# A change to a kernel

A Trainium2 kernel in raw Bass. Each change is traced through the code before it is run; then its result is given, and at the end why.

## The inputs

From the reference program:

~~~python
kernel_name = 'mk_adj_resnorm_d2_adj_r2_282e44'
~~~

The reference program's inputs, by name, type and shape:

~~~text
x: float32 [8, 1024, 128]
adj: float32 [1024, 1024]
L0_gnn_W1: float32 [128, 256]
L0_gnn_W2: float32 [256, 512]
L0_gnn_W3: float32 [512, 128]
L1_gnn_Wg0: float32 [128, 128]
L1_gnn_bg0: float32 [128]
L1_gnn_Wg1: float32 [128, 128]
L1_gnn_bg1: float32 [128]
L1_gnn_Wih: float32 [4, 512, 128]
L1_gnn_Whh: float32 [4, 512, 128]
L1_gnn_bih: float32 [4, 512]
L1_gnn_bhh: float32 [4, 512]
~~~

## The kernel

This version passes the check below. Parts that the changes do not touch are left out, as marked.

~~~python
from collections import namedtuple
from contextlib import ExitStack
import numpy as np
import concourse.bass as bass
import concourse.mybir as mybir
F32 = mybir.dt.float32
F32R = mybir.dt.float32r
I32 = mybir.dt.int32
ALU = mybir.AluOpType
ACT = mybir.ActivationFunctionType
P = 128
BANK = 512
BANKS = 8
HI, LO = 0, 1
EPS = 1e-5
LN_STEPS = 2 + 2 + 4 + 3
SKIPS = 4
GI, GF, GG, GO = range(4)
BLOCKS, RUNS = 4, 12
RUN, PITCH = 86, 88
PER_BLOCK = RUNS // BLOCKS
OPEN_BLOCK = PER_BLOCK * RUN
def node_order(n):
    return np.arange(n).reshape(n // BLOCKS, BLOCKS).T.reshape(n)
def build(nc, x, adj_t, w1, w2, w3, wg0, bg0, wg1, bg1, wih_t, whh_t, bih, bhh, out):
    B, N, F = x.shape[0], P * x.shape[2], x.shape[3]
    H1, H2 = w1.shape[1], w2.shape[1]
    MT = N // P
    HALVES = N // BANK
    K2, K3 = H1 // P, H2 // P
    PAIRS = B // 2
# ... lines 32 to 34 left out
    with ctx:
        base = (nc.sbuf_base + 63) // 64 * 64
        top = [base]
        def place(nbytes):
            at = top[0]
            top[0] += (nbytes + 63) // 64 * 64
            return at
        def sb(name, shape, dt, at=None):
            size = 4 * int(np.prod(shape[1:]))
            return nc.alloc_sbuf_tensor_at(name, shape, dt, offset=place(size) if at is None else at)
        KB = 1024
# ... lines 46 to 49 left out
        xb = sb("xb", [P, B, MT, F], F32, xb_at)
# ... lines 51 to 76 left out
        WIDE, NARROW = BANK + 2, 4 * RUN
        lstm_end = [r3_at]
        def lstm(name, shape, dt):
            at = lstm_end[0]
            lstm_end[0] += (4 * int(np.prod(shape[1:])) + 63) // 64 * 64
            return sb(name, shape, dt, at)
# ... lines 83 to 99 left out
        OUT_BEFORE_LATE = 4
# ... lines 101 to 113 left out
        NORMS = 3 * MT
        stats = sb("stats", [P, NORMS, 6], F32)
        mv = sb("mv", [P, NORMS, 2], F32)
        took_wait = sb("took_wait", [P, 2], F32)
        newton = sb("newton", [P, 3, NORMS], F32)
        assert top[0] <= nc.sbuf_usable_end
        ps = ctx.enter_context(nc.psum_tensor("ps", [P, BANKS, BANK], F32))
        def sem(name):
            return ctx.enter_context(nc.semaphore(name))
# ... lines 123 to 132 left out
        ln_step = sem("ln_step")
# ... lines 134 to 140 left out
        acc_step = sem("acc_step")
        acc_hi, acc_lo = sem("acc_hi"), sem("acc_lo")
        sum_mm, sum_hi, sum_lo = sem("sum_mm"), sem("sum_hi"), sem("sum_lo")
        bias_mm, bias_set = sem("bias_mm"), sem("bias_set")
        bias_add = sem("bias_add")
        lw_hi, lw_lo = sem("lw_hi"), sem("lw_lo")
        gate_mm = sem("gate_mm")
        gate_act = sem("gate_act")
        cell_done = sem("cell_done")
        tanh_done = sem("tanh_done")
        h_done = sem("h_done")
        runs_set = sem("runs_set")
        fin_mm = sem("fin_mm")
        fin_add = sem("fin_add")
        shift_set = sem("shift_set")
        out_ready = sem("out_ready")
        open_set = sem("open_set")
        out_early, out_done = sem("out_early"), sem("out_done")
        out_part = [sem("out_part0"), sem("out_part1"), sem("out_part2")]
        rows_done = [sem("rows_done0"), sem("rows_done1")]
        A1, P1, A2, P2, P3, A3 = HALVES, MT * H1 // BANK, HALVES * K2, HALVES * K3, 2 * HALVES, MT // 2
        A_MM = A1 + P1 + A2 + P2 + P3
        A_LO = A_MM + 1
        A_MM_PAIR, A_LO_PAIR = 2 * A_MM + A3, 2 * A_LO + A3
        A_HI = A_LO - HALVES
        A_HI_PAIR = 2 * A_HI
        PRE = ["adj0 left", "x0 first", "adj0 right", "x1 first", "x0 rest", "adj1 left", "adj1 right",
               "adj2 left", "adj2 right", "x1 rest", "adj3 left", "adj3 right", "adj4", "adj5", "adj6", "w1", "adj7",
               "w2 w3"]
        X_FIRST, HALVED = 2, 4
        A_PRE = len(PRE) - 1
        def prepared(name):
            return PRE.index(name) + 1
        H2_UNIT, S3_UNIT, TURNED = 0, 1, 2
        TAIL_UNITS = ([(H2_UNIT, 0, g) for g in range(K3)] + [(H2_UNIT, 1, 0), (H2_UNIT, 1, 1), (S3_UNIT, 0, 0), (H2_UNIT, 1, 2), (H2_UNIT, 1, 3),
                      (TURNED, 0, 0), (S3_UNIT, 1, 0), (TURNED, 1, 0)])
        assert K3 == 4 and len(TAIL_UNITS) == P2 + P3
        def tail_unit(j, *unit):
            return j * A_MM + A1 + P1 + A2 + TAIL_UNITS.index(unit)
        assert A_MM_PAIR % BANKS == 0
        def a_lo_of(q):
            if q < 0:
                return a_lo_of(q + A_MM_PAIR) - A_LO_PAIR
            if q >= 2 * A_MM:
                return 2 * A_LO + (q - 2 * A_MM) + 1
            j, r = divmod(q, A_MM)
            return j * A_LO + r + 1 + (r >= A1 + P1 + A2)
        def a_lo_of_first(q):
            if q < 0:
                return 0
            if q >= A_MM + A1:
                return a_lo_of(q)
            return q - A_MM + A1 + 2 if q >= A_MM else q + 2 + (A1 if q >= A1 else 0)
        LW = 2 * SKIPS - 1
        B_PRE = MT
        ADDED = 7
        B_MM = 8
        GB = 6
        def splits(slot):
            return slot < B - 1
        def units_of(slot):
            return [item[:2] for item in items(slot) if not isinstance(item, Step)
                    and (item[0] in ("wg0", "wg1") or item[0] in ("adj_x", "adj_h") and item[3] == MT)]
        def unit_at(slot, name, i):
            return units_of(slot).index((name, i))
        def bank_of(slot, name, half):
            if slot > 0:
                return GB + half
            return (4 if name == "adj_h" else 2) + half
        def b_lo_of(slot, name, i):
            before_it = units_of(slot)[:unit_at(slot, name, i)]
            return len(before_it) + 1 + (splits(slot) and ("adj_h", 1) in before_it)
        def split_at(slot):
            return b_lo_of(slot, "adj_h", 1) + 1
        Step = namedtuple("Step", "stream p s w0 n back held")
        WINDOWS = {1: BANK, 2: N // 2, 3: 4 * RUN, 4: 3 * RUN}
        X, Y, Z = 0, 1, 2
        def step(stream, p, s, w0=0, back=None, held=False):
            return Step(stream, p, s, w0, WINDOWS[p], (2 if stream == X else 1) if back is None else back, held)
        def finished_by(item, begun):
            begun.append(item)
            last = len(begun) - item.held
            ended, begun[:] = begun[:last], begun[last:]
            return ended
        FIRST = [("adj_x", 0, 0, 6), ("rowsum",), ("adj_x", 0, 6, 8), ("adj_x", 1, 0, 5), ("bias",), ("wg0", 0), ("adj_x", 1, 5, 8), ("adj_h", 0, 0, 2),
                 ("wg0", 1), ("adj_h", 0, 2, 4), ("adj_h", 1, 0, 4), ("weights",), ("adj_h", 0, 4, 8), ("adj_h", 1, 4, 8), ("split",), ("wg1", 0), ("wg1", 1)]
        SECOND = [("pair_stats",), ("adj_x", 0, 0, 8), ("adj_x", 1, 0, 4), step(Y, 1, 0), ("adj_x", 1, 4, 8), ("wg0", 0), ("wg0", 1),
                  step(Y, 1, 0, BANK), ("pair_root",), ("adj_h", 0, 0, 8), step(Y, 2, 0), ("adj_h", 1, 0, 8), ("split",), ("wg1", 0),
                  step(Y, 2, 1), ("wg1", 1)]
        SLOT = [step(Y, 1, 0), ("stats", 0, 8, 3), ("adj_x", 0, 0, 8), ("ahead",), step(X, 3, 0),
# ... lines 231 to 236 left out
        THIRD = [("adj_x", 0, 0, 8), step(Y, 1, 0), ("ahead",), step(X, 3, 0),
# ... lines 238 to 240 left out
                step(X, 4, 2), ("adj_h", 1, 6, 8), ("split",), ("wg1", 0), ("ahead",),
                step(X, 4, 3, held=True), ("ahead",), step(Y, 2, 0), ("wg1", 1), ("pair_scale",),
                ("ahead",), ("fin", 0, 4, 2), step(Y, 2, 1), ("fin", 4, 8, 2)]
        DRAIN = [("ahead",), ("stats", 0, 8, 3), ("adj_x", 0, 0, 8), step(Y, 1, 0), ("adj_x", 1, 0, 7),
                step(X, 3, 0), ("wg0", 0), ("adj_x", 1, 7, 8), step(X, 3, 1), step(Y, 1, 0, BANK, held=True),
                ("wg0", 1), ("root", 0, 8, 3), step(X, 3, 2), ("scale", 0, 8, 3), ("adj_h", 0, 0, 7),
                ("adj_h", 1, 0, 8), ("adj_h", 0, 7, 8), ("ahead",), step(X, 4, 0), ("wg1", 1), ("wg1", 0),
                step(Y, 2, 0)]
        LAST = [step(Z, 1, 0), step(Y, 2, 1, back=2), step(X, 4, 1, back=3, held=True),
                step(Z, 1, 0, BANK, held=True), step(Y, 3, 0, back=2, held=True), ("fin", 0, 4, 3),
                step(X, 4, 2, back=3, held=True), step(Z, 2, 0, held=True), step(Y, 3, 1, back=2),
                ("stats", 0, 2, 3), step(Z, 2, 1), step(Y, 3, 2, back=2, held=True), step(Z, 3, 0),
                ("stats", 2, 3, 3), step(X, 4, 3, back=3, held=True), step(Y, 4, 0, back=2), step(Z, 3, 1),
                step(Y, 4, 1, back=2), step(Z, 3, 2), ("ahead",), ("fin", 4, 8, 3),
                step(Y, 4, 2, back=2, held=True), step(Z, 4, 0), ("fin", 0, 4, 2), ("ahead",),
                step(Y, 4, 3, back=2, held=True), ("stats", 3, 8, 3), step(Z, 4, 1), ("busy", 6), ("fin", 4, 8, 2),
                ("stats", 0, 8, 2), step(Z, 4, 2), ("root2", 0, 8, 2), ("ahead",), ("busy", 7), step(Z, 4, 3), ("shift", 0, 8, 3),
                ("shift", 0, 8, 2), ("fin", 0, 4, 1), ("fin", 4, 8, 1), ("stats", 0, 8, 1), ("root", 0, 8, 1),
                ("shift", 6, 8, 1), ("scale", 0, 6, 1)]
        SLOTS = B + 1
        OPEN_TILES = (BLOCKS - 1) * MT // BLOCKS
        LAST_PARTS = [item[1:3] for item in LAST if not isinstance(item, Step) and item[0] in ("scale", "shift")
                      and item[3] == 1]
        BY_PARTS = B - 1 - len(rows_done)
        def rows_ready(slot, t0, t1, back):
            e = slot - back
            if e == B - 1:
                return out_part[LAST_PARTS.index((t0, t1))]
            return rows_done[e - BY_PARTS] if e >= BY_PARTS else out_ready
        def parts_of(e):
            return sum(not isinstance(item, Step) and item[0] in ("scale", "shift") and slot - item[3] == e
                       for slot, full in ((B - 1, DRAIN), (B, LAST)) for item in full)
        TWO_ROOTS = B - 2
        NORM_COLUMN = {B - 3: MT, B - 2: 0, B - 1: 2 * MT}
        def norm_column(e):
            return NORM_COLUMN.get(e, 0)
        def items(slot):
            if slot == SLOTS - 1:
                return LAST
            full = DRAIN if slot == B - 1 else (FIRST, SECOND, THIRD)[slot] if slot < 3 else SLOT
            kept = []
            for i, item in enumerate(full):
                if item == ("ahead",):
                    back = next(u for u in full[i:] if isinstance(u, Step)).back
                elif item[0] in ("rowsum", "bias", "weights", "pair_stats", "pair_root", "pair_scale"):
                    back = 0
                elif isinstance(item, Step):
                    back = item.back
                else:
                    back = item[-1] if item[0] in ("fin", "stats", "root", "root2", "scale", "shift") else 0
                if slot < back:
                    continue
                if isinstance(item, Step) and slot == 1:
                    item = item._replace(held=False)
                kept.append(item)
            return kept
        def gates_of(s):
            return (GI, GG, GO) if s == 0 else (GI, GG, GF, GO)
        def steps_of(slot):
            return [item for item in items(slot) if isinstance(item, Step)]
        def count(slot, name):
            return sum(item[0] == name for item in items(slot) if not isinstance(item, Step))
        def ends(u):
            return u.p == SKIPS and u.s == SKIPS - 1
        def cell_steps(u):
            return (2 if u.s > 0 else 0) + (0 if ends(u) else 2)
        def high_counts(slot):
            n, begun, counts = 0, [], []
            for u in steps_of(slot):
                n += 2 if u.s > 0 else 0
                for v in finished_by(u, begun):
                    n += 0 if ends(v) else 2
                    counts.append(n)
            return counts
        PER_SLOT = {
# ... lines 316 to 324 left out
        AHEAD = {k: [sum(f(m) for m in range(n)) for n in range(SLOTS + 1)] for k, f in PER_SLOT.items()}
        LOOP0 = 3
        TURNS = (B - 1 - LOOP0) // 2
        PER_TURN = {k: v[LOOP0 + 2] - v[LOOP0] for k, v in AHEAD.items()}
        assert PER_TURN["gate"] % GB == 0
        def ahead(what, slot, turn, more=0):
            n = AHEAD[what][slot] + more
            return n if turn is None else turn * PER_TURN[what] + n
        def batch_of(slot, turn, back):
            n = slot - back
            return n if turn is None else turn * 2 + n
        def slots(eng, body):
            for slot in range(LOOP0):
                body(slot, None)
            with eng.Fori(0, TURNS) as turn:
                for slot in (LOOP0, LOOP0 + 1):
                    body(slot, turn)
            for slot in range(LOOP0 + 2 * TURNS, SLOTS):
                body(slot, None)
        def before(slot, k, same):
            back, at = 0, k
            while True:
                own_steps = steps_of(slot - back)
                for i in range(at - 1, -1, -1):
                    if same(own_steps[i], back):
                        return sum(len(steps_of(slot - b)) for b in range(1, back + 1)) + k - i
                back += 1
                if slot - back < 1:
                    return None
                at = len(steps_of(slot - back))
        def needs(slot, k):
            u = steps_of(slot)[k]
            if u.s > 0:
                return before(slot, k, lambda v, b: b + v.back == u.back
                              and (v.p, v.s, v.w0) == (u.p, u.s - 1, u.w0))
            if u.p == 1:
                return None
            return before(slot, k, lambda v, b: b + v.back == u.back and (v.p, v.s) == (u.p - 1, u.p - 2))
        def high_count(slot, k):
            first = slot
            while k < 0:
                first -= 1
                k += len(steps_of(first))
            return AHEAD["cell"][first] - AHEAD["cell"][slot] + high_counts(first)[k]
        def span(u):
            return slice(0, u.n)
        def h_in(slot, back):
            return ht_last if slot - back == B - 1 else ht
        def runs_in(slot, back):
            return hw_last if slot - back == B - 1 else hw_late if slot - back == B - 2 else hw
        def full_in(slot, back):
            return hfull_last if slot - back == B - 1 else hfull_late if slot - back == B - 2 else hfull
        def rows_kept(slot, back):
            return slot - back >= B - 2
        def rows_by_node(u, slot):
            full = full_in(slot, u.back)[:]
            if u.p == 1:
                b = u.w0 * BLOCKS // N
                return full.rearrange("q (b u) -> q b u", b=BLOCKS)[:, b:b + 2, 0:N // BLOCKS]
            return full.rearrange("q (w s u) -> q s w u", w=2, s=2)[:, 1, :, 0:N // BLOCKS]
        def gates_in(stream):
            return (gates_x, gates, gates_last)[stream]
        def hstep_in(stream):
            return (hstep_x, hstep, hstep_last)[stream]
        def place_before(slot, k):
            u = steps_of(slot)[k]
            return before(slot, k, lambda v, b: v.stream == u.stream and span(v).start < span(u).stop
                          and span(u).start < span(v).stop)
        def inputs_of(u, slot, i):
            if u.p == 1:
                return h0[:, i, u.w0:u.w0 + u.n]
            if u.p == 2:
                return h_in(slot, u.back)[:, i, :].rearrange("q (w s u) -> q s w u", w=2, s=2)[:, u.s]
            return runs_in(slot, u.back)[:, i, :].rearrange("q (w s v) -> q s w v", s=u.p, v=PITCH)[:, u.s, :, 0:RUN]
        def spread(of, first, rows):
            return bass.AP(tensor=of, offset=first, ap=[[int(np.prod(of.shape[1:])), P], *rows,
                                                        [1, PER_BLOCK], [PER_BLOCK, RUN]])
        def half_of_runs(part, odd):
            return part.rearrange("q (a b s v) -> q s b a v", a=PER_BLOCK, s=2, v=PITCH)[:, odd, :, :, 0:RUN]
        def loop_slot_steps_match():
            for slot in (LOOP0, LOOP0 + 1):
                for k in range(len(steps_of(slot))):
                    assert needs(slot, k) == needs(slot + 2, k)
                    if needs(slot, k) is not None:
                        assert high_count(slot, k - needs(slot, k)) == high_count(slot + 2, k - needs(slot, k))
        loop_slot_steps_match()
        def whh(p):
            return SKIPS + p - 2
        def f32(ap):
            return ap.bitcast(F32)
        block = ctx.enter_context(nc.Block())
        @block.sync
        def _(sp):
            def load_x(j):
                sp.dma_start(xb[:, j], x[j]).then_inc(x_in[j], 16)
            for m in range(MT):
                sp.dma_start(square[:, m, :], adj_t[m * P:(m + 1) * P, :]).then_inc(adj_in[m], 16)
                if m == 0:
                    load_x(0)
                    load_x(1)
                if m == 4:
                    sp.dma_start(w0_raw[:, 0:H1], w1).then_inc(w1_in, 16)
            sp.dma_start(w0_raw[:, H1:H1 + K2 * H2].rearrange("p (k g) -> p k g", k=K2),
                         w2.rearrange("(k p) g -> p k g", p=P)).then_inc(w0_in, 16)
            sp.dma_start(w0_raw[:, H1 + K2 * H2:].rearrange("p (k g) -> p k g", k=K3),
                         w3.rearrange("(k p) g -> p k g", p=P)).then_inc(w0_in, 16)
            for b in range(2, B):
                sp.dma_start(xb[:, b], x[b]).then_inc(xr_in, 16)
            for k, small in enumerate((wg0, wg1, bg0, bg1)):
                sp.dma_start(wg_raw[:, k, :], small).then_inc(lw_in, 16)
            sp.dma_start(lb_raw[:, 0, :], bih).then_inc(lw_in, 16)
            sp.dma_start(lb_raw[:, 1, :], bhh).then_inc(lw_in, 16)
            sp.dma_start(lw_raw[:, 0:SKIPS, :], wih_t.rearrange("s f g -> f s g")).then_inc(lw_in, 16)
            sp.dma_start(lw_raw[:, SKIPS:, :], whh_t[1:].rearrange("s f g -> f s g")).then_inc(lw_in, 16)
            sp.wait_ge(a_mm, PAIRS * A_MM_PAIR - A3)
            for m in range(MT):
                sp.dma_start(adj_raw[:, m, :], adj_t[m * P:(m + 1) * P, :]).then_inc(adj_in[m], 16)
            with sp.Fori(0, OUT_BEFORE_LATE) as b:
                sp.wait_ge(out_ready, b + 2)
                sp.dma_start(out[bass.ds(b, 1)].rearrange("b p t c -> p (b t) c"),
                             xb[:, bass.ds(b, 1)].rearrange("p b t c -> p (b t) c")).then_inc(out_early, 16)
            for b in range(OUT_BEFORE_LATE, B - 1):
                if b < BY_PARTS:
                    sp.wait_ge(out_ready, b + 2)
                else:
                    sp.wait_ge(rows_done[b - BY_PARTS], parts_of(b))
                sp.dma_start(out[b], xb[:, b]).then_inc(out_done, 16)
            for v, (t0, t1) in enumerate(LAST_PARTS):
                sp.wait_ge(out_part[v], 1)
                sp.dma_start(out[B - 1][:, t0:t1, :],
                             xb[:, B - 1, t0:t1, :]).then_inc(out_done, 16)
            sp.wait_ge(out_early, 16 * OUT_BEFORE_LATE)
            sp.wait_ge(out_done, 16 * (B - 1 + len(LAST_PARTS) - OUT_BEFORE_LATE))
        @block.gpsimd
        def _(pool):
            nc.gpsimd.memset(ident_f[:], 1.0).then_inc(eye_set, 1)
            pool.wait_ge(eye_set, 1)
            nc.gpsimd.affine_select(out=ident_f[:], in_=ident_f[:], compare_op=ALU.is_equal, fill=0.0,
                                    base=0, pattern=[[-1, P]], channel_multiplier=1).then_inc(eye_set, 1)
            back = 1
            for slot in range(back, SLOTS):
                steps = steps_of(slot)
                ready = max(k for k, u in enumerate(steps) if u.p == 1 and u.back == back)
                if slot - back < B - 2:
                    ready = max([ready] + [k for k, u in enumerate(steps) if (u.p, u.s) == (4, 2)])
                if slot - back == B - 2:
                    pool.wait_ge(out_early, 16 * OUT_BEFORE_LATE)
                pool.wait_ge(h_done, AHEAD["unit"][slot] + ready + 1)
                of, to = h_in(slot, back), runs_in(slot, back)
                for i in (HI, LO):
                    last = nc.gpsimd.tensor_copy(half_of_runs(to[:, i, :], 0), f32(spread(of, i * N, [[N // 2, 2]])))
                last.then_inc(runs_set, 1)
        @block.tensor
        def _(pe):
            def product(dst, stat, mov, start, stop):
                pe.matmul(dst, stat(HI), mov(HI), start=start, stop=False)
                pe.matmul(dst, stat(HI), mov(LO), start=False, stop=False)
                return pe.matmul(dst, stat(LO), mov(HI), start=False, stop=stop)
            def adj_by(dst, src, half, m0=0, m1=MT, tile_ready=None):
                for m in range(m0, m1):
                    if tile_ready is not None:
                        tile_ready(m)
                    last = product(dst, lambda i: src(i, m),
                                   lambda i: adj[:, i, m, half * BANK:(half + 1) * BANK], m == 0, m == MT - 1)
                return last
            def pair_products(it, first=False):
                waited = [-A_PRE]
                lo_of = a_lo_of_first if first else a_lo_of
                def lo_reached(n):
                    if n > waited[0]:
                        waited[0] = n
                        pe.wait_ge(a_lo, it * A_LO_PAIR + (A_PRE + n))
                def bank_free(q):
                    if first and q < A_MM and q % BANKS in (A_MM % BANKS, A_MM % BANKS + 1):
                        lo_reached(lo_of(A_MM + q % BANKS - A_MM % BANKS))
                    elif first and A_MM <= q - BANKS < A_MM + A1:
                        lo_reached(lo_of(q - 2 * BANKS))
                    else:
                        lo_reached(lo_of(q - BANKS))
                def turn_half(j, half):
                    q = tail_unit(j, TURNED, half, 0)
                    bank_free(q)
                    lo_reached(lo_of(tail_unit(j, S3_UNIT, half, 0)))
                    for t in range(4):
                        nt = (4 * half + t) * P
                        last = pe.transpose(ps[:, q % BANKS, t * F:(t + 1) * F], s3t[:, nt:nt + P], ident_f[:])
                    last.then_inc(a_mm, 1)
                for j in range(2):
# ... lines 513 to 515 left out
                    if first:
                        def hi_by_now(name):
                            pe.wait_ge(a_hi, prepared(name))
                        def lo_by_now(name):
                            lo_reached(prepared(name) - A_PRE)
                        X0, X1 = (node, 0), (node_b, A_MM)
                        def term(elem, m, half, a, b):
                            of, q0 = elem
                            pe.matmul(ps[:, (q0 + half) % BANKS, :], of[:, a, m * P:(m + 1) * P],
                                      adj[:, b, m, half * BANK:(half + 1) * BANK],
                                      start=(m == 0 and (a, b) == (HI, HI)), stop=False)
                        def by_half(elem, m, half):
                            of, q0 = elem
                            product(ps[:, (q0 + half) % BANKS, :], lambda i: of[:, i, m * P:(m + 1) * P],
                                    lambda i: adj[:, i, m, half * BANK:(half + 1) * BANK],
                                    False, True).then_inc(a_mm, 1)
                        for m in range(MT) if j == 0 else ():
                            names = ([f"adj{m} left", f"adj{m} right"] if m < HALVED else [f"adj{m}"] * HALVES)
# ... lines 534 to 592 left out
                            def x_tile(i, m):
                                return node[:, i, m * P:(m + 1) * P]
# ... lines 595 to 619 left out
                            def h1_ready(m):
                                lo_reached(lo_of(h1_unit + m // per))
# ... lines 622 to 663 left out
            IDLE = (3, 2)
            def idle_products(n):
                for _ in range(n):
                    pe.matmul(ps[:, BANKS - 3, :], s3[:, HI, 0, 0, :],
                              s3[:, HI, 0:2].rearrange("p t j c -> p (t j c)"), start=True, stop=True)
# ... lines 669 to 674 left out
            def bias_product(dst, stat, mov, start):
                return pe.matmul(dst, stat, mov, start=start, stop=True)
            def pe_slot(slot, turn):
                waited = [-B_MM - 1]
                def lo_reached(n):
                    if n > waited[0]:
                        waited[0] = n
                        pe.wait_ge(b_lo, ahead("lo", slot, turn, B_PRE + n))
                def bank_free(name, i):
                    mine = units_of(slot)
                    held = [u for u in mine[:unit_at(slot, name, i)] if bank_of(slot, *u) == bank_of(slot, name, i)]
                    if held:
                        lo_reached(b_lo_of(slot, *held[-1]))
                    elif slot == 2:
                        lo_reached(b_lo_of(1, "wg1", i) - PER_SLOT["lo"](1))
                    elif slot >= 3:
                        pe.wait_ge(fin_add, ahead("fin", slot, turn, i - 1))
                def mm_unit(name, half):
                    return ps[:, bank_of(slot, name, half), :]
                if slot == 1:
                    pe.wait_ge(a_lo, A_PRE + PAIRS * A_LO_PAIR)
                def hi_reached(n):
                    pe.wait_ge(b_hi, ahead("lo", slot, turn, B_PRE + n))
                k, gate, n_fin, begun = 0, 0, 0, False
                for item in items(slot):
# ... lines 700 to 707 left out
                        def gate_bank(a):
                            return ps[:, (AHEAD["gate"][slot] + gate + a) % GB, 0:u.n]
                        def gate_bank_free(a):
                            n = gate + a + 1 - GB
                            if AHEAD["gate"][slot] + n > 0:
                                pe.wait_ge(gate_act, ahead("gate", slot, turn, n))
                        def h_ready():
                            pe.wait_ge(h_done, ahead("unit", slot, turn, k - reads + 1))
                        def high_ready():
                            pe.wait_ge(cell_step, ahead("cell", slot, turn, high_count(slot, k - reads)))
                        def gate_products(weight, state, start, stop, low_ready=None):
                            def term(a, i, j, last=False):
                                done = pe.matmul(gate_bank(a), lw[:, i, weight, names[a] * F:(names[a] + 1) * F],
                                                 state(j), start=start and (i, j) == (HI, HI), stop=stop and last)
                                if stop and last:
                                    done.then_inc(gate_mm, 1)
# ... lines 724 to 757 left out
                        def tile_split(m):
                            pe.wait_ge(b_lo, m + 1)
# ... lines 760 to 811 left out
                        def h_tile_ready(m):
                            lo_reached(b_lo_of(slot, "wg0", m // 4))
# ... lines 814 to 817 left out
                    elif item[0] == "wg1":
# ... lines 819 to 826 left out
                        pe.matmul(mm_unit("wg1", half), wgs[:, HI, 1, :], z[:, LO, cols],
                                  start=False, stop=True).then_inc(b_mm, 1)
                    elif item[0] == "busy":
                        pe.wait_ge(gate_act, ahead("gate", slot, turn, gate))
                        for _ in range(item[1]):
                            pe.matmul(ps[:, (AHEAD["gate"][slot] + gate + 4) % GB, :], wgs[:, HI, 0, :],
                                      lw[:, HI, 0, :], start=True, stop=True)
                    elif item[0] == "fin":
                        _, t0, t1, back = item
                        if t1 <= OPEN_TILES:
                            pe.wait_ge(open_set, batch_of(slot, turn, back) + 1)
                        else:
                            last_step = before(slot, k, lambda w, b: b + w.back == back and w.p == SKIPS
                                               and w.s == SKIPS - 1)
                            pe.wait_ge(h_done, ahead("unit", slot, turn, k - last_step + 1))
                        if slot < B:
                            lo_reached(b_lo_of(slot, "wg1", n_fin))
                            assert n_fin < 2
                        else:
                            lo_reached(0)
                            if n_fin > 1:
                                pe.wait_ge(fin_add, ahead("fin", slot, turn, n_fin - 1))
                        for t in range(t0, t1):
                            at = t // 2 * OPEN_BLOCK + t % 2 * P
                            last = pe.transpose(ps[:, GB + n_fin % 2, (t - t0) * F:(t - t0 + 1) * F],
                                                full_in(slot, back)[:, at:at + P], ident_f[:])
                        last.then_inc(fin_mm, 1)
                        n_fin += 1
            slots(pe, pe_slot)
        @block.scalar
        def _(act):
            def x_hi(batch, done):
                src = xb[:, batch:batch + 1] if isinstance(batch, int) else xb[:, bass.ds(batch, 1)]
                nc.scalar.activation(node[:, HI, :], src.rearrange("p b t c -> p (b t c)"),
                                     ACT.Copy).then_inc(done, 1)
            squares = [0]
            def square_here(m, cols):
                act.wait_ge(adj_in[m], 16)
                nc.scalar.activation(square[:, m, cols], square[:, m, cols], ACT.Square).then_inc(sq_act, 1)
                squares[0] += 1
                act.wait_ge(sq_act, squares[0])
            def adj_hi(m, cols):
                nc.scalar.activation(adj[:, HI, m, cols], square[:, m, cols], ACT.Copy).then_inc(a_hi, 1)
            def x_part_hi(dst, src):
                nc.scalar.activation(dst, src.rearrange("p t c -> p (t c)"), ACT.Copy).then_inc(a_hi, 1)
# ... lines 872 to 915 left out
                    def hi_part(dst, func):
                        act.wait_ge(a_mm, mm0 + (q + 1))
                        nc.scalar.activation(dst, ps[:, (j * A_MM + q) % BANKS, :], func).then_inc(a_hi, 1)
# ... lines 919 to 951 left out
            for m in range(MT):
                act.wait_ge(adj_in[m], 32)
                if m < MT - 1:
                    act.wait_ge(adj_used, (PAIRS - 1) * (MT - 1) + (m + 1))
                else:
                    act.wait_ge(a_mm, PAIRS * A_MM_PAIR)
                nc.scalar.activation(adj[:, HI, m, :], adj_raw[:, m, :], ACT.Copy).then_inc(b_hi, 1)
            act.wait_ge(acc_step, ADDED - 1)
            nc.scalar.activation(h0[:, HI, :], tile_sum[:], ACT.Copy).then_inc(acc_hi, 1)
            def act_slot(slot, turn):
                def hi_part(name, half, dst, func):
                    act.wait_ge(b_mm, ahead("mm", slot, turn, unit_at(slot, name, half) + 1))
                    nc.scalar.activation(dst, ps[:, bank_of(slot, name, half), :], func).then_inc(b_hi, 1)
                k, gate, begun, n_ended, n_shift = 0, 0, [], 0, 0
                for item in items(slot):
# ... lines 967 to 1013 left out
                    elif item[0] == "shift":
# ... lines 1015 to 1018 left out
                        for t in range(*item[1:3]):
                            rows = xb[:, b:b + 1, t, :] if isinstance(b, int) else xb[:, bass.ds(b, 1), t, :]
                            rows = rows.rearrange("p b c -> p (b c)")
                            last = nc.scalar.activation(rows, rows, ACT.Identity, bias=newton[:, 2, col + t:col + t + 1],
                                                        scale=newton[:, 1, col + t:col + t + 1])
                        last.then_inc(rows_ready(slot, *item[1:]), 1)
            slots(act, act_slot)
        @block.vector
        def _(dve):
            def lo_part(dst, src, hi, done):
                nc.vector.tensor_tensor(dst, src, f32(hi), ALU.subtract).then_inc(done, 1)
            def lo_relu(dst, src, hi, done):
                nc.vector.scalar_tensor_tensor(out=dst, in0=src, scalar=0.0, in1=f32(hi), op0=ALU.max,
                                               op1=ALU.subtract).then_inc(done, 1)
            def pick(b, n):
                return slice(b, b + n) if isinstance(b, int) else bass.ds(b, n)
            def x_lo(batch, done):
                src = xb[:, batch:batch + 1] if isinstance(batch, int) else xb[:, bass.ds(batch, 1)]
                lo_part(node[:, LO, :], src.rearrange("p b t c -> p (b t c)"), node[:, HI, :], done)
            def row_stats(groups):
                nc.vector.memset(took_wait[:, 0:1], 0.0)
                for g, rows in groups:
                    last = nc.vector.bn_stats(stats[:, g, :], rows)
                return last
            def group_stats(groups, at, free=None):
                row_stats(groups).then_inc(ln_step, 1)
                dve.wait_ge(ln_step, at + 1)
                if free is not None:
                    dve.wait_ge(*free)
                nc.vector.memset(took_wait[:, 1:2], 0.0)
                for g, _ in groups:
                    last = nc.vector.bn_aggr(mv[:, g, :], stats[:, g, :])
                last.then_inc(ln_step, 1)
# ... lines 1052 to 1078 left out
            def scale_rows(groups, at, done):
                dve.wait_ge(ln_step, at + LN_STEPS)
                for g, rows in groups:
                    last = nc.vector.tensor_scalar(rows, rows, mv[:, g, 0:1], newton[:, 1, g:g + 1],
                                                   ALU.subtract, ALU.mult)
                last.then_inc(done, 1)
            def square_part(landed, m, cols):
                dve.wait_ge(landed, 16)
                nc.vector.tensor_tensor(square[:, m, cols], square[:, m, cols], square[:, m, cols],
                                        ALU.mult).then_inc(sq_done, 1)
            def adj_lo(m, cols):
                lo_part(adj[:, LO, m, cols], square[:, m, cols], adj[:, HI, m, cols], a_lo)
            def x_part_lo(dst, src, hi):
                lo_part(dst, src.rearrange("p t c -> p (t c)"), hi, a_lo)
# ... lines 1093 to 1140 left out
                    def bank():
                        return ps[:, (j * A_MM + q) % BANKS, :]
                    def hi_ready():
                        dve.wait_ge(a_hi, hi0 + (n_hi + 1))
# ... lines 1145 to 1191 left out
            def pair_sums(it):
                for u in range(A3):
                    q = 2 * A_MM + u
                    dve.wait_ge(a_mm, it * A_MM_PAIR + (q + 1))
                    rows = xb[:, pick(it * 2, 2), 2 * u:2 * u + 2, :]
                    nc.vector.tensor_tensor(rows, rows, ps[:, q % BANKS, :].rearrange(
                        "p (t j c) -> p j t c", t=2, j=2), ALU.add).then_inc(a_lo, 1)
            def pair_rows(it):
                return [(MT * j + t, xb[:, pick(it * 2 + j, 1), t, :].rearrange("p b c -> p (b c)"))
                        for j in range(2) for t in range(MT)]
            def pair_stats(it):
                dve.wait_ge(a_lo, it * A_LO_PAIR + (A_PRE + A_LO_PAIR))
                group_stats(pair_rows(it), it * LN_STEPS)
# ... lines 1205 to 1217 left out
            nc.vector.tensor_scalar(brow[:], f32(bparts[:, HI, :, :]), sel[:, 2:3], None,
                                    ALU.mult).then_inc(own, 1)
            dve.wait_ge(own, 3)
            nc.vector.scalar_tensor_tensor(out=brow[:].rearrange("p a c -> p (a c)"),
# ... lines 1222 to 1228 left out
            for m in range(MT):
                for n in range(1 if m == 0 else m + 2, min(m + 3, ADDED)):
# ... lines 1231 to 1233 left out
                    nc.vector.tensor_tensor(tile_sum[:], adj_raw[:, 0, :] if n == 1 else tile_sum[:],
                                            adj_raw[:, n, :], ALU.add).then_inc(acc_step, 1)
                dve.wait_ge(b_hi, m + 1)
                lo_part(adj[:, LO, m, :], adj_raw[:, m, :], adj[:, HI, m, :], b_lo)
# ... lines 1238 to 1241 left out
            def dve_slot(slot, turn):
                def hi_ready(n):
                    dve.wait_ge(b_hi, ahead("lo", slot, turn, B_PRE + n))
                gate, n_cell, n_fin, n_norm, begun, n_ended = 0, 0, 0, 0, [], 0
                def in_place(u, g):
                    return gates_in(u.stream)[:, g, span(u)]
                def step_reached(n):
                    dve.wait_ge(cell_step, ahead("cell", slot, turn, n))
                for item in items(slot):
                    if isinstance(item, Step) or item == ("end",):
                        if isinstance(item, Step):
                            u = item
                            def work(g):
                                return in_place(u, g)
# ... lines 1256 to 1263 left out
                            if u.s == 0:
                                nc.vector.tensor_tensor(work(4), work(GI), work(GG), ALU.mult).then_inc(cell_done, 1)
                            else:
                                nc.vector.tensor_tensor(work(GI), work(GI), work(GG), ALU.mult).then_inc(cell_step, 1)
                                dve.wait_ge(gate_act, ahead("gate", slot, turn, gate + 3))
                                nc.vector.tensor_tensor(work(GF), work(GF), work(4), ALU.mult).then_inc(cell_step, 1)
                                n_cell += 2
                                step_reached(n_cell)
                                nc.vector.tensor_tensor(work(4), work(GI), work(GF), ALU.add).then_inc(cell_done, 1)
                            gate += len(gates_of(u.s))
                            ended = finished_by(u, begun)
# ... lines 1275 to 1277 left out
                        for v in ended:
# ... lines 1279 to 1281 left out
                            if ends(v):
                                block = full_in(slot, v.back)[:, (BLOCKS - 1) * OPEN_BLOCK:]
                                nc.vector.tensor_tensor(
                                    block.rearrange("q (v a) -> q a v", a=PER_BLOCK),
                                    h.rearrange("q (a v) -> q a v", a=PER_BLOCK),
                                    tanh.rearrange("q (a v) -> q a v", a=PER_BLOCK), ALU.mult).then_inc(h_done, 1)
                                continue
                            kept = rows_kept(slot, v.back)
                            if kept and v.p < 3 and v.s == v.p - 1:
                                h, tanh = (part.rearrange("q (b u) -> q b u", b=2) for part in (h, tanh))
                                rows = rows_by_node(v, slot)
                                nc.vector.tensor_tensor(rows, h, tanh, ALU.mult).then_inc(cell_step, 1)
                                h = rows
                            else:
                                nc.vector.tensor_tensor(h, h, tanh, ALU.mult).then_inc(cell_step, 1)
                            step_reached(n_cell + 1)
                            if v.s < v.p - 1:
# ... lines 1299 to 1317 left out
                            if kept and (v.p, v.s) == (3, 2):
                                rows = bass.AP(tensor=full_in(slot, v.back), offset=2 * OPEN_BLOCK,
                                               ap=[[BLOCKS * OPEN_BLOCK, P], [1 - OPEN_BLOCK, BLOCKS - 1],
                                                   [PER_BLOCK, RUN]])
                                nc.vector.tensor_copy(rows, h[:, 0:BLOCKS - 1]).then_inc(open_set, 1)
                            lo_part(lo, h, hi, h_done)
                            n_cell += 2
                            if (v.p, v.s) == (3, 2) and not kept:
# ... lines 1326 to 1329 left out
                                nc.vector.tensor_tensor(full_in(slot, v.back)[:].rearrange(
                                    "q (b v a) -> q b a v", b=BLOCKS, a=PER_BLOCK)[:, 0:BLOCKS - 1], hi, lo,
                                    ALU.add).then_inc(open_set, 1)
                        continue
                    if item[0] == "weights":
# ... lines 1335 to 1347 left out
                    elif item[0] == "rowsum":
# ... lines 1349 to 1351 left out
                        nc.vector.tensor_scalar(rowsum[:], f32(h0[:, HI, :]), sel[:, 0:1], None,
                                                ALU.mult).then_inc(own, 1)
                        dve.wait_ge(own, own_pre + 1)
                        nc.vector.scalar_tensor_tensor(
                            out=rowsum[:], in0=f32(h0[:, LO, :]), scalar=sel[:, 1:2], in1=f32(rowsum[:]),
                            op0=ALU.mult, op1=ALU.add).then_inc(sum_lo, 1)
                    elif item[0] == "wg0":
                        if slot == 0:
                            dve.wait_ge(bias_set, 1 + item[1])
                        dve.wait_ge(b_mm, ahead("mm", slot, turn, unit_at(slot, "wg0", item[1]) + 1))
                        unit = ps[:, bank_of(slot, *item[:2]), :]
                        nc.vector.tensor_tensor(unit, unit, bias0[item[1]][:], ALU.add).then_inc(bias_add, 1)
                        hi_ready(b_lo_of(slot, "wg0", item[1]))
                        lo_relu(node[:, LO, cols], ps[:, bank_of(slot, *item[:2]), :], node[:, HI, cols], b_lo)
                    elif item[0] == "adj_h" and item[3] == MT:
                        hi_ready(b_lo_of(slot, "adj_h", item[1]))
                        lo_part(z[:, LO, cols], ps[:, bank_of(slot, *item[:2]), :], z[:, HI, cols], b_lo)
                    elif item[0] == "split":
                        hi_ready(b_lo_of(slot, "adj_h", 1) + 1)
                        x_lo(batch_of(slot, turn, -1), b_lo)
                    elif item[0] == "wg1":
                        hi_ready(b_lo_of(slot, "wg1", item[1]))
                        lo_relu(h0[:, LO, cols], ps[:, bank_of(slot, *item[:2]), :], h0[:, HI, cols], b_lo)
                    elif item[0] == "fin":
                        _, t0, t1, back = item
                        dve.wait_ge(fin_mm, ahead("fin", slot, turn, n_fin + 1))
                        rows = xb[:, pick(batch_of(slot, turn, back), 1), t0:t1, :].rearrange(
                            "p b t c -> p (b t c)")
                        nc.vector.tensor_tensor(rows, rows, ps[:, GB + n_fin % 2, 0:(t1 - t0) * F],
                                                ALU.add).then_inc(fin_add, 1)
                        n_fin += 1
                    elif item[0] in ("stats", "root", "root2", "scale", "shift"):
                        b = batch_of(slot, turn, item[-1])
                        t0, t1 = item[1:3]
                        e = slot - item[-1]
                        col = norm_column(e)
                        groups = [(col + t, xb[:, pick(b, 1), t, :].rearrange("p b c -> p (b c)")) for t in range(t0, t1)]
                        at = PAIRS * LN_STEPS + ahead("norm", slot, turn, n_norm)
                        if item[0] == "stats":
                            dve.wait_ge(fin_add, ahead("fin", slot, turn, n_fin))
                            free = (out_ready, e if e == TWO_ROOTS else b + 1)
                            group_stats(groups, at, free if t0 == 0 and e < B - 1 else None)
                            n_norm += 2
                        elif item[0] == "root":
                            inverse_root(groups, at - 2)
                            n_norm += LN_STEPS - 2
                        elif item[0] == "root2":
                            assert e == TWO_ROOTS
                            inverse_root([(g, None) for g in range(2 * MT)], at - 2)
                            n_norm += LN_STEPS - 2
                        elif item[0] == "scale":
                            scale_rows(groups, at - LN_STEPS, rows_ready(slot, *item[1:]))
                        else:
                            dve.wait_ge(ln_step, at)
                            nc.vector.scalar_tensor_tensor(
                                out=newton[:, 2, col + t0:col + t1], in0=mv[:, col + t0:col + t1, 0], scalar=-1.0,
                                in1=newton[:, 1, col + t0:col + t1],
                                op0=ALU.mult, op1=ALU.mult).then_inc(shift_set, 1)
            slots(dve, dve_slot)
def kernel(x, adj, L0_gnn_W1, L0_gnn_W2, L0_gnn_W3, L1_gnn_Wg0, L1_gnn_bg0, L1_gnn_Wg1, L1_gnn_bg1,
           L1_gnn_Wih, L1_gnn_Whh, L1_gnn_bih, L1_gnn_bhh):
    import concourse.bacc as bacc
    from concourse.bass_utils import run_bass_kernel_spmd
    def rows(b):
        return np.broadcast_to(b, (P, b.shape[0]))
    def per_feature(b):
        return np.asarray(b).reshape(SKIPS, 4, P).transpose(2, 0, 1).reshape(P, SKIPS * 4)
# ... lines 1419 to 1429 left out
    for name, a in host.items():
        a = np.ascontiguousarray(a)
        arrays[f"in_{name}"] = a
        args.append(nc.dram_tensor(f"in_{name}", a.shape, mybir.dt.from_np(a.dtype), kind="ExternalInput").ap())
    out = nc.dram_tensor("out_0", (b, P, n // P, f), F32, kind="ExternalOutput").ap()
# ... lines 1435 to 1438 left out
~~~

## The check

Each version is built for the chip and then run in the instruction-level simulator with its race detector on. The run must end, and the outputs must be finite and agree with the reference within bounds. A version can fail by a data race, a semaphore race, a deadlock, NaN or inf, wrong values, a read of memory that it has not written, or a refusal by the build. The simulator fills memory that was never written with NaN and refuses most reads of bytes that still belong to an earlier tile. The race detector takes semaphore waits and drains, with what follows from them, as order. Queue order serves between TensorE's matmuls and transposes, except in the row-tile case below; on another engine it does not order a compute instruction's write after an earlier compute instruction's read, whatever the distance. It also counts as data races, when nothing orders them, two engines on one PSUM bank and 32-partition quadrant, reads included; two matmuls from different row tiles of one tiling mode into one bank and quadrant; and two Pool instructions in which different Q7 cores both read or both write the same 16 partitions, the cores being counted from each operand's start partition. A wait on an engine's compute instruction covers its earlier compute instructions. Most reads of SBUF or PSUM bytes last written under another tensor's name are refused, padding included.

## Change 1, to the kernel above

~~~diff
--- before.py
+++ after.py
@@ -153,6 +153,7 @@
         fin_mm = sem("fin_mm")
         fin_add = sem("fin_add")
         shift_set = sem("shift_set")
+        pool_add = sem("pool_add")
         out_ready = sem("out_ready")
         open_set = sem("open_set")
         out_early, out_done = sem("out_early"), sem("out_done")
@@ -253,10 +254,12 @@
                 ("stats", 2, 3, 3), step(X, 4, 3, back=3, held=True), step(Y, 4, 0, back=2), step(Z, 3, 1),
                 step(Y, 4, 1, back=2), step(Z, 3, 2), ("ahead",), ("fin", 4, 8, 3),
                 step(Y, 4, 2, back=2, held=True), step(Z, 4, 0), ("fin", 0, 4, 2), ("ahead",),
-                step(Y, 4, 3, back=2, held=True), ("stats", 3, 8, 3), step(Z, 4, 1), ("busy", 6), ("fin", 4, 8, 2),
-                ("stats", 0, 8, 2), step(Z, 4, 2), ("root2", 0, 8, 2), ("ahead",), ("busy", 7), step(Z, 4, 3), ("shift", 0, 8, 3),
-                ("shift", 0, 8, 2), ("fin", 0, 4, 1), ("fin", 4, 8, 1), ("stats", 0, 8, 1), ("root", 0, 8, 1),
-                ("shift", 6, 8, 1), ("scale", 0, 6, 1)]
+                step(Y, 4, 3, back=2, held=True), ("stats", 3, 8, 3), ("stats", 0, 4, 2), step(Z, 4, 1), ("ahead",),
+                ("fin", 4, 8, 2), ("stats", 4, 8, 2), step(Z, 4, 2), ("root2", 0, 8, 2), ("ahead",),
+                ("fin", 0, 4, 1), ("busy", 3), step(Z, 4, 3, held=True), ("fin", 4, 6, 1), ("stats", 0, 2, 1),
+                ("end",), ("shift", 0, 8, 2), ("pool_scale", 0, 8, 3), ("stats", 2, 6, 1), ("fin", 6, 8, 1),
+                ("stats", 6, 8, 1), ("root", 0, 8, 1), ("shift", 5, 8, 1), ("scale", 0, 5, 1)]
+        POOL_ADDS = ()
         SLOTS = B + 1
         OPEN_TILES = (BLOCKS - 1) * MT // BLOCKS
         LAST_PARTS = [item[1:3] for item in LAST if not isinstance(item, Step) and item[0] in ("scale", "shift")
@@ -268,12 +271,18 @@
                 return out_part[LAST_PARTS.index((t0, t1))]
             return rows_done[e - BY_PARTS] if e >= BY_PARTS else out_ready
         def parts_of(e):
-            return sum(not isinstance(item, Step) and item[0] in ("scale", "shift") and slot - item[3] == e
+            return sum(not isinstance(item, Step) and item[0] in ("scale", "shift", "pool_scale") and slot - item[3] == e
                        for slot, full in ((B - 1, DRAIN), (B, LAST)) for item in full)
         TWO_ROOTS = B - 2
         NORM_COLUMN = {B - 3: MT, B - 2: 0, B - 1: 2 * MT}
         def norm_column(e):
             return NORM_COLUMN.get(e, 0)
+        def pool_adds(slot, item):
+            return slot == B and item[1:] in POOL_ADDS
+        def adds_so_far(slot, n_fin):
+            first = [item for item in items(slot) if item[0] == "fin"][:n_fin]
+            by_pool = sum(pool_adds(slot, item) for item in first)
+            return by_pool, n_fin - by_pool
         def items(slot):
             if slot == SLOTS - 1:
                 return LAST
@@ -287,7 +296,7 @@
                 elif isinstance(item, Step):
                     back = item.back
                 else:
-                    back = item[-1] if item[0] in ("fin", "stats", "root", "root2", "scale", "shift") else 0
+                    back = item[-1] if item[0] in ("fin", "stats", "root", "root2", "scale", "shift", "pool_scale") else 0
                 if slot < back:
                     continue
                 if isinstance(item, Step) and slot == 1:
@@ -474,6 +483,29 @@
                 for i in (HI, LO):
                     last = nc.gpsimd.tensor_copy(half_of_runs(to[:, i, :], 0), f32(spread(of, i * N, [[N // 2, 2]])))
                 last.then_inc(runs_set, 1)
+            n_fin, n_norm = 0, 0
+            for item in items(B):
+                if item[0] == "fin":
+                    _, t0, t1, back = item
+                    if pool_adds(B, item):
+                        pool.wait_ge(fin_mm, AHEAD["fin"][B] + n_fin + 1)
+                        rows = xb[:, B - back, t0:t1, :].rearrange("p t c -> p (t c)")
+                        nc.gpsimd.tensor_tensor(rows, rows, ps[:, GB + n_fin % 2, 0:(t1 - t0) * F],
+                                                ALU.add).then_inc(pool_add, 1)
+                    n_fin += 1
+                elif item[0] == "stats":
+                    n_norm += 2
+                elif item[0] in ("root", "root2"):
+                    n_norm += LN_STEPS - 2
+                elif item[0] == "pool_scale":
+                    _, t0, t1, back = item
+                    pool.wait_ge(ln_step, PAIRS * LN_STEPS + AHEAD["norm"][B] + n_norm)
+                    for t in range(t0, t1):
+                        g = norm_column(B - back) + t
+                        rows = xb[:, B - back, t, :]
+                        last = nc.gpsimd.tensor_scalar(rows, rows, mv[:, g, 0:1], newton[:, 1, g:g + 1],
+                                                       ALU.subtract, ALU.mult)
+                    last.then_inc(rows_ready(B, t0, t1, back), 1)
         @block.tensor
         def _(pe):
             def product(dst, stat, mov, start, stop):
@@ -844,8 +876,11 @@
                             assert n_fin < 2
                         else:
                             lo_reached(0)
-                            if n_fin > 1:
-                                pe.wait_ge(fin_add, ahead("fin", slot, turn, n_fin - 1))
+                            by_pool, by_dve = adds_so_far(slot, n_fin - 1) if n_fin > 1 else (0, 0)
+                            if by_pool:
+                                pe.wait_ge(pool_add, by_pool)
+                            if by_dve:
+                                pe.wait_ge(fin_add, ahead("fin", slot, turn, by_dve))
                         for t in range(t0, t1):
                             at = t // 2 * OPEN_BLOCK + t % 2 * P
                             last = pe.transpose(ps[:, GB + n_fin % 2, (t - t0) * F:(t - t0 + 1) * F],
@@ -1374,6 +1409,9 @@
                         lo_relu(h0[:, LO, cols], ps[:, bank_of(slot, *item[:2]), :], h0[:, HI, cols], b_lo)
                     elif item[0] == "fin":
                         _, t0, t1, back = item
+                        if pool_adds(slot, item):
+                            n_fin += 1
+                            continue
                         dve.wait_ge(fin_mm, ahead("fin", slot, turn, n_fin + 1))
                         rows = xb[:, pick(batch_of(slot, turn, back), 1), t0:t1, :].rearrange(
                             "p b t c -> p (b t c)")
@@ -1388,7 +1426,11 @@
                         groups = [(col + t, xb[:, pick(b, 1), t, :].rearrange("p b c -> p (b c)")) for t in range(t0, t1)]
                         at = PAIRS * LN_STEPS + ahead("norm", slot, turn, n_norm)
                         if item[0] == "stats":
-                            dve.wait_ge(fin_add, ahead("fin", slot, turn, n_fin))
+                            by_pool, by_dve = adds_so_far(slot, n_fin) if slot == B else (0, n_fin)
+                            if by_pool:
+                                dve.wait_ge(pool_add, by_pool)
+                            if by_dve or slot < B:
+                                dve.wait_ge(fin_add, ahead("fin", slot, turn, by_dve))
                             free = (out_ready, e if e == TWO_ROOTS else b + 1)
                             group_stats(groups, at, free if t0 == 0 and e < B - 1 else None)
                             n_norm += 2
~~~

### Trace

1. Hunks in order.
- `pool_add = sem(...)`: one new semaphore.
- LAST reordered from `("stats", 3, 8, 3)` on. It splits stats, splits the last fin as (4,6)/(6,8), holds Z 4 3 with an `("end",)`, turns shift back 3 into `pool_scale`, and cuts the final rows at 5. `POOL_ADDS = ()`.
- `parts_of` and the `items` back list accept `pool_scale`; helpers `pool_adds` and `adds_so_far` are added.
- Pool gets a tail over `items(B)`: possible adds from PSUM, and `tensor_scalar` on xb with mv and newton.
- PE fin waits go by `by_pool`/`by_dve` (banks 6 and 7).
- DVE fin may skip; DVE stats waits are split in the same way.

2. Does Pool touch PSUM? The Trainium skill says GpSimd cannot. The line `nc.gpsimd.tensor_tensor(rows, rows, ps[...])` stands under `if pool_adds(B, item)`, which tests `item[1:] in POOL_ADDS`, an empty tuple. It is always False, so no such instruction is built. `adds_so_far(B, n)` returns (0, n). `pool_add` is never waited on or incremented.

3. PE fin in LAST. The order is 0:(0,4,3), 1:(4,8,3), 2:(0,4,2), 3:(4,8,2), 4:(0,4,1), 5:(4,6,1), 6:(6,8,1). The bank is `GB + n_fin % 2`. Fin 2 waits for 1 add, which frees bank 6. Fin 5 (bank 7) waits for 4 adds, covering fin 3. Fin 6 (bank 6) waits for 5 adds, covering fin 4. These equal the old `n_fin - 1`, so no PE write meets a DVE read.

4. Are tiles 4 and 5 of the last batch complete when fin (4,6,1) starts? `OPEN_TILES` = 3*8//4 = 6, so t1 = 6 takes the `open_set` branch with value B-1+1 = B. Tile 5 covers columns 2*258+128 = 644 to 771, below 774, so only blocks 0 to 2 are read. The `(3, 2)` copy starts at 516 with step 1-258: block 2 run 0, block 1 run 1, block 0 run 2. With run = 4a+b these are runs 2, 5 and 8, the final p=3 runs. The p=4 end writes only `(BLOCKS - 1) * OPEN_BLOCK` onward. `.then_inc(open_set, 1)` covers the earlier DVE writes. Closed.

5. Fin (6,8,1) has t1 = 8, so it waits on `h_done` for Z 4 3. PE's k is then the full step count, and `k - last_step + 1` is that step's index plus one. With `held=True`, `finished_by` leaves Z 4 3 in begun, so its h_done must come from `("end",)`. DVE accepts it: `if isinstance(item, Step) or item == ("end",)`. The lines that take ended from begun there are left out, as is ACT's branch; the tag belongs to the unmodified code. `high_counts(B)` becomes one entry shorter, but no step follows Z 4 3 to index it.

6. Is there a cycle around the held step? DVE: Z 4 2, root2, fin (0,4,1), Z 4 3, fin (4,6,1), stats, end, shift, stats, fin (6,8,1). PE: Z 4 2, ahead, fin (0,4,1), busy, Z 4 3, fin (4,6,1), fin (6,8,1). Fin (0,4,1) needs open_set from Z 3 2 and three adds, all earlier. Z 4 3 needs h of Z 4 2, which is unheld and finishes before root2. Fin (4,6,1) needs four adds, all before Z 4 3. PE can queue at fin (6,8,1) while DVE reaches end; DVE's end needs only ACT's tanh. No wait points forward.

7. The remaining busy writes bank `(gate + 4) % GB` after all earlier gates are activated, while Z 4 3 uses gate to gate+3. These banks differ, even with `ahead` opened earlier. The new `ahead` before fin (4,8,2) serves Z 4 2. `gate_bank_free(3)` asks for gate-2, which is two of Z 4 1's four gates, all already issued. The rest of the ahead branch is left out.

8. Fin (4,8,2) needs Y 4 3, held until Z 4 1 finishes in both orders. DVE's new `("stats", 0, 4, 2)` before Z 4 1 needs three adds, its own earlier ones. Its free wait is `(out_ready, B-2)`. SP's `b + 2` rule puts B-4 at B-2, which DRAIN's `scale` met. Stats (4,8,2) carries no free wait, but the same DVE queue has already taken it. Back-to-back groups rewrite took_wait; the `ln_step` waits stand between the writes.

9. Stats coverage: B-2 by 0–4 and 4–8; B-1 by 0–2, 2–6 and 6–8, each after the fins of its tiles (6, 6 and 7 adds). Root follows all three. Shift 5–8 and scale 0–5 cover eight tiles. `LAST_PARTS` = [(5,8),(0,5)], so two of the three `out_part` semaphores are used, and SP loops over the same list.

10. Pool scale. At the item, n_norm = 2*5 (stats before root2) + 9 + 2 (stats 0,2,1) = 21. DVE increments by the same rules, so the wait stands after root2, which covers columns 0 to 15. Batch B-3 uses columns 8 to 15 (`NORM_COLUMN` gives MT). The body of inverse_root is left out. Its count is used identically by `scale_rows` and shift waits. Later writes go to columns 16 to 23, so mv and newton stay still for Pool.

11. Is the Pool instruction legal? xb, mv and newton are SBUF fp32 from partition 0; rows are [P, F] and scalars [P, 1]. This is DVE's own tensor_scalar form, and the Trainium skill gives no rule against it on GpSimd. All operands start at partition 0, so each core keeps its own 16 partitions. The eight instructions touch different tiles, and the result is the same (x-mean)*inv.

12. Who else touches xb[B-3]? DVE's add and bn_stats precede the awaited ln_step. SP waits `rows_done[0]` for `parts_of(B-3)` = 1 (BY_PARTS = B-3). Only Pool's last instruction increments it, covering the seven before. ACT's shift (0,8,2) increments `rows_done[1]` once; shift_set now has two producers in item order. ACT's shift wait line is left out, but DVE issues exactly one increment per shift item.

13. Pool reaches its tail after its run-copy loop. The last trip needs h_done of the Z p=1 steps, early in LAST, so SP's wait is satisfied.

14. Nothing found fails. The riskiest new access is Pool's in-place scaling of xb[B-3], closed by the `ln_step` wait before it and `rows_done[0]` after it. The remaining doubt is the left-out `("end",)` handling and the builder's acceptance of the Pool tensor_scalar. A pass is expected.

Verdict before the run: it passes the check (chance of passing: 88 in 100).

### Result

The version passed the check.

## Why change 1 passed

A near version failed with a data race:

~~~text
RaceCondition: Single-core race (core 0)
READ(xb_51) without proper synchronization with prior op WRITE(xb_51) which is DVE instruction #1023, but this READ is only synchronized with DVE instructions through #1021.
Prior Instruction I-7537 : DVE TensorTensor out=[dt.float32@xb_51_set:R[DVE_tmp_7542][[8192, 128], [1, 512]]] in=[dt.float32@xb_51_set:R[DVE_tmp_7542][[8192, 128], [1, 512]], dt.float32@ps_set+3584:[[4096, 128], [1, 512]]] op=AluOpType.add  update:S[fin_add]++1
Current Instruction I-7551 : DVE BNStats out=[dt.float32@stats_96_set+24:[[144, 128], [1, 6]]] in=[dt.float32@xb_51_set+4608:[[8192, 128], [1, 128]]] 
~~~

From that version to this one:

~~~diff
--- before.py
+++ after.py
@@ -258,5 +258,5 @@
                 ("fin", 4, 8, 2), ("stats", 4, 8, 2), step(Z, 4, 2), ("root2", 0, 8, 2), ("ahead",),
                 ("fin", 0, 4, 1), ("busy", 3), step(Z, 4, 3, held=True), ("fin", 4, 6, 1), ("stats", 0, 2, 1),
-                ("end",), ("shift", 0, 8, 2), ("shift", 0, 8, 3), ("stats", 2, 6, 1), ("fin", 6, 8, 1),
+                ("end",), ("shift", 0, 8, 2), ("pool_scale", 0, 8, 3), ("stats", 2, 6, 1), ("fin", 6, 8, 1),
                 ("stats", 6, 8, 1), ("root", 0, 8, 1), ("shift", 5, 8, 1), ("scale", 0, 5, 1)]
         POOL_ADDS = ()
@@ -1430,5 +1430,5 @@
                             if by_pool:
                                 dve.wait_ge(pool_add, by_pool)
-                            if by_dve:
+                            if by_dve or slot < B:
                                 dve.wait_ge(fin_add, ahead("fin", slot, turn, by_dve))
                             free = (out_ready, e if e == TWO_ROOTS else b + 1)
~~~

The likeliest place to break was the stats wait. In the check, a VectorE read after a VectorE write of the same bytes needs a wait or an explicit drain; on the chip, the Trainium skill's vector engine page reports stale reads between consecutive VectorE instructions without a wait, though one instruction in between also removed them. In slots below B, the stats code takes `(0, n_fin)` without calling `adds_so_far`. DRAIN opens with `("ahead",), ("stats", 0, 8, 3)`, before any fin, so `by_dve` is 0. That zero does not mean nothing is owed: `ahead("fin", slot, turn, 0)` still counts every fin of the earlier slots. `if by_dve or slot < B:` keeps that wait.

The near version had `if by_dve:` and skipped it. Its message fits that line. Taking the printed offsets as elements, 4608 in xb is batch 4, tile 4 (1024 per batch, 128 per tile), and 24 in stats is group 4. With 8192 elements per partition B is 8, so this is DRAIN's stats in slot 7, back 3. The prior write adds bank 7 (3584 / 512) over 512 elements and increments `fin_add`: likely slot 6's `("fin", 4, 8, 2)`. The read is covered through DVE #1021 only; the write is #1023.

The kernel before the change waited unconditionally. The other difference, `shift` against `pool_scale`, does not touch this pair.

The trace in hindsight. The pass was forecast, but without closing the near version's risk: steps 2, 8 and 9 checked the stats waits only for slot B, and no step tried `slot < B` with `by_dve` equal to 0. Step 10 is false in "Later writes go to columns 16 to 23": `("shift", 0, 8, 2)`, issued after the awaited stats, writes `newton[:, 2, 0:8]`. Its conclusion stands, since Pool reads row 1, columns 8 to 15. Steps 5, 7, 10 and 12 rested partly on left-out lines. The pass settles, for the build and simulator, the `("end",)` handling and the Pool `tensor_scalar`; a chip run is not run.

To carry over. When a cumulative semaphore wait is put behind a test on a local count, evaluate it where that count is 0 in every slot that shares the code, because the running total may still carry a needed order from earlier slots.
